# Cross-attention score bias: double-buffered transposed queries, with the negated row maxima placed into them by DMA

A Trainium2 kernel in raw Bass, reviewed for correctness before it was run.

## The reference

~~~python
import numpy as np
import jax
import jax.numpy as jnp
def _softmax(x, axis=-1):
    return jax.nn.softmax(x, axis=axis)
def _gelu(x):
    return jax.nn.gelu(x, approximate=True)
def _silu(x):
    return jax.nn.silu(x)
def _sigmoid(x):
    return jax.nn.sigmoid(x)
def _layernorm(x, axis=-1, eps=1e-05):
    m = jnp.mean(x, axis=axis, keepdims=True)
    v = jnp.var(x, axis=axis, keepdims=True)
    return (x - m) / jnp.sqrt(v + eps)
def _scatter_add(tgt, idx, src, axis=0):
    return tgt.at[idx].add(src)
def _segment_sum(src, seg, n):
    return jax.ops.segment_sum(src, seg, n)
kernel_name = 'mk_decoder_postln_d1_seqx_r4_b943f8'
def setup_inputs(seed: int=0):
    np.random.seed(seed)
    _w = jnp.asarray
    def _rec_inputs():
        import jax
        import jax.numpy as jnp
        _rk = jax.random.key(seed)
        x = -1.394e-06 + 0.9999 * jax.random.normal(jax.random.fold_in(_rk, 1), (32, 128, 256), jnp.float32)
        _lenS = 128 - jax.random.randint(jax.random.fold_in(_rk, 7), (32,), 0, max(1, 128 // 4) + 1, jnp.int32)
        _lenS2 = 128 - jax.random.randint(jax.random.fold_in(_rk, 8), (32,), 0, max(1, 128 // 4) + 1, jnp.int32)
        _ctx_1024P = jax.random.normal(jax.random.fold_in(_rk, 11), (32, 16, 256), jnp.float32)
        _ctx_1024c = jax.random.dirichlet(jax.random.fold_in(_rk, 511), 0.3 * jnp.ones((16,), jnp.float32), (32, 128))
        _ctx_1024t = jnp.einsum('bsk,bkd->bsd', _ctx_1024c, _ctx_1024P)
        _ctx_1024t = _ctx_1024t * jax.lax.rsqrt(jnp.mean(jnp.square(_ctx_1024t)) + 1e-12) * 0.953939
        ctx_1024 = -0.000292821 + 1.00034 * (_ctx_1024t + 0.3 * jax.random.normal(jax.random.fold_in(_rk, 611), (32, 128, 256), jnp.float32))
        return (x, ctx_1024)
    x, ctx_1024 = _rec_inputs()
    def _L0_attn_setup():
        import jax, jax.numpy as jnp
        import numpy as np
        import math
        H = 16
        EPS = 1e-06
        def _apply_kernel(x, orf):
            m, d_k = orf.shape
            proj = jnp.einsum('bhld,md->bhlm', x, orf) / d_k ** 0.25
            norm = jnp.sum(x * x, axis=-1, keepdims=True) / (2.0 * math.sqrt(d_k))
            return (jnp.exp(proj - norm) + EPS) / math.sqrt(m)
        key = jax.random.key(seed)
        ks = jax.random.split(key, 10)
        B, L, D, m = (4, 1024, 256, 64)
        d_k = D // H
        s = 1.0 / math.sqrt(D)
        return {'x': jax.random.normal(ks[0], (B, L, D), jnp.float32), 'Wq': jax.random.normal(ks[1], (D, D), jnp.float32) * s, 'bq': jax.random.normal(ks[2], (D,), jnp.float32) * s, 'Wk': jax.random.normal(ks[3], (D, D), jnp.float32) * s, 'bk': jax.random.normal(ks[4], (D,), jnp.float32) * s, 'Wv': jax.random.normal(ks[5], (D, D), jnp.float32) * s, 'bv': jax.random.normal(ks[6], (D,), jnp.float32) * s, 'Wo': jax.random.normal(ks[7], (D, D), jnp.float32) * s, 'bo': jax.random.normal(ks[8], (D,), jnp.float32) * s, 'orf': jax.random.normal(ks[9], (m, d_k), jnp.float32)}
    _L0_attn_all = _L0_attn_setup()
    _L0_attn_in = {k: v for k, v in _L0_attn_all.items() if k in ('Wq', 'bq', 'Wk', 'bk', 'Wv', 'bv', 'Wo', 'bo', 'orf')}
    del _L0_attn_all
    def _L0_xattn_setup():
        import jax, jax.numpy as jnp
        import numpy as np
        N_HEADS = 16
        D_EMBED = 256
        D_HEAD = D_EMBED // N_HEADS
        B, S = (2, 512)
        key = jax.random.key(seed)
        ks = jax.random.split(key, 6)
        k = jax.random.normal(ks[0], (B, S, D_EMBED), dtype=jnp.float32)
        q = jax.random.normal(ks[1], (B, S, D_EMBED), dtype=jnp.float32)
        v = jax.random.normal(ks[2], (B, S, D_EMBED), dtype=jnp.float32)
        scale = 1.0 / np.sqrt(D_HEAD)
        Wk = jax.random.normal(ks[3], (D_HEAD, D_HEAD), dtype=jnp.float32) * scale
        Wq = jax.random.normal(ks[4], (D_HEAD, D_HEAD), dtype=jnp.float32) * scale
        Wv = jax.random.normal(ks[5], (D_HEAD, D_HEAD), dtype=jnp.float32) * scale
        return {'k': k, 'q': q, 'v': v, 'Wk': Wk, 'Wq': Wq, 'Wv': Wv}
    _L0_xattn_all = _L0_xattn_setup()
    _L0_xattn_in = {k: v for k, v in _L0_xattn_all.items() if k in ('Wk', 'Wq', 'Wv')}
    del _L0_xattn_all
    def _L0_ffn_setup():
        import jax, jax.numpy as jnp
        import numpy as np
        HIDDEN = 256
        INNER = 1024
        def _weight_quant(w):
            scale = 1.0 / jnp.clip(jnp.mean(jnp.abs(w)), 1e-05)
            wq = jnp.clip(jnp.round(w * scale), -1.0, 1.0) / scale
            return w + jax.lax.stop_gradient(wq - w)
        def _act_quant(x):
            scale = 127.0 / jnp.clip(jnp.max(jnp.abs(x), axis=-1, keepdims=True), 1e-05)
            xq = jnp.clip(jnp.round(x * scale), -128.0, 127.0) / scale
            return x + jax.lax.stop_gradient(xq - x)
        def _bitlinear(x, w):
            return jnp.einsum('bsi,oi->bso', _act_quant(x), _weight_quant(w))
        key = jax.random.key(seed)
        k0, k1, k2, k3 = jax.random.split(key, 4)
        x = jax.random.normal(k0, (4, 512, HIDDEN), dtype=jnp.float32)
        w_gate = jax.random.normal(k1, (INNER, HIDDEN), dtype=jnp.float32) / np.sqrt(HIDDEN)
        w_up = jax.random.normal(k2, (INNER, HIDDEN), dtype=jnp.float32) / np.sqrt(HIDDEN)
        w_down = jax.random.normal(k3, (HIDDEN, INNER), dtype=jnp.float32) / np.sqrt(INNER)
        return {'x': x, 'w_gate': w_gate, 'w_up': w_up, 'w_down': w_down}
    _L0_ffn_all = _L0_ffn_setup()
    _L0_ffn_in = {k: v for k, v in _L0_ffn_all.items() if k in ('w_gate', 'w_up', 'w_down')}
    del _L0_ffn_all
    return {'x': x, 'ctx_1024': ctx_1024, 'L0_attn_Wq': _L0_attn_in['Wq'], 'L0_attn_bq': _L0_attn_in['bq'], 'L0_attn_Wk': _L0_attn_in['Wk'], 'L0_attn_bk': _L0_attn_in['bk'], 'L0_attn_Wv': _L0_attn_in['Wv'], 'L0_attn_bv': _L0_attn_in['bv'], 'L0_attn_Wo': _L0_attn_in['Wo'], 'L0_attn_bo': _L0_attn_in['bo'], 'L0_attn_orf': _L0_attn_in['orf'], 'L0_xattn_Wk': _L0_xattn_in['Wk'], 'L0_xattn_Wq': _L0_xattn_in['Wq'], 'L0_xattn_Wv': _L0_xattn_in['Wv'], 'L0_ffn_w_gate': _L0_ffn_in['w_gate'], 'L0_ffn_w_up': _L0_ffn_in['w_up'], 'L0_ffn_w_down': _L0_ffn_in['w_down']}
def reference(x, ctx_1024, L0_attn_Wq, L0_attn_bq, L0_attn_Wk, L0_attn_bk, L0_attn_Wv, L0_attn_bv, L0_attn_Wo, L0_attn_bo, L0_attn_orf, L0_xattn_Wk, L0_xattn_Wq, L0_xattn_Wv, L0_ffn_w_gate, L0_ffn_w_up, L0_ffn_w_down):
    import jax
    import jax.numpy as jnp
    def _L0_attn_ref(x, Wq, bq, Wk, bk, Wv, bv, Wo, bo, orf):
        import jax, jax.numpy as jnp
        import numpy as np
        import math
        H = 16
        EPS = 1e-06
        def _apply_kernel(x, orf):
            m, d_k = orf.shape
            proj = jnp.einsum('bhld,md->bhlm', x, orf) / d_k ** 0.25
            norm = jnp.sum(x * x, axis=-1, keepdims=True) / (2.0 * math.sqrt(d_k))
            return (jnp.exp(proj - norm) + EPS) / math.sqrt(m)
        B, L, D = x.shape
        d_k = D // H
        def split(y):
            return y.reshape(B, L, H, d_k).transpose(0, 2, 1, 3)
        q = split(x @ Wq.T + bq)
        k = split(x @ Wk.T + bk)
        v = split(x @ Wv.T + bv)
        q_phi = _apply_kernel(q, orf)
        k_phi = _apply_kernel(k, orf)
        kv = jnp.einsum('bhlm,bhld->bhmd', k_phi, v)
        ksum = jnp.sum(k_phi, axis=2)
        num = jnp.einsum('bhlm,bhmd->bhld', q_phi, kv)
        den = jnp.einsum('bhlm,bhm->bhl', q_phi, ksum)
        out = num / den[..., None]
        out = out.transpose(0, 2, 1, 3).reshape(B, L, D)
        return out @ Wo.T + bo
    def _L0_xattn_ref(k, q, v, Wk, Wq, Wv):
        import jax, jax.numpy as jnp
        import numpy as np
        N_HEADS = 16
        D_EMBED = 256
        D_HEAD = D_EMBED // N_HEADS
        B, S = (2, 512)
        b, s, _ = k.shape
        kh = k.reshape(b, s, N_HEADS, D_HEAD)
        qh = q.reshape(b, s, N_HEADS, D_HEAD)
        vh = v.reshape(b, s, N_HEADS, D_HEAD)
        kh = jnp.einsum('bshd,ed->bshe', kh, Wk)
        qh = jnp.einsum('bshd,ed->bshe', qh, Wq)
        vh = jnp.einsum('bshd,ed->bshe', vh, Wv)
        scores = jnp.einsum('bqhd,bkhd->bhqk', qh, kh) / np.sqrt(D_HEAD).astype(np.float32)
        attn = jax.nn.softmax(scores, axis=-1)
        out = jnp.einsum('bhqk,bkhd->bqhd', attn, vh)
        return out.reshape(b, s, D_EMBED)
    def _L0_ffn_ref(x, w_gate, w_up, w_down):
        import jax, jax.numpy as jnp
        import numpy as np
        HIDDEN = 256
        INNER = 1024
        def _weight_quant(w):
            scale = 1.0 / jnp.clip(jnp.mean(jnp.abs(w)), 1e-05)
            wq = jnp.clip(jnp.round(w * scale), -1.0, 1.0) / scale
            return w + jax.lax.stop_gradient(wq - w)
        def _act_quant(x):
            scale = 127.0 / jnp.clip(jnp.max(jnp.abs(x), axis=-1, keepdims=True), 1e-05)
            xq = jnp.clip(jnp.round(x * scale), -128.0, 127.0) / scale
            return x + jax.lax.stop_gradient(xq - x)
        def _bitlinear(x, w):
            return jnp.einsum('bsi,oi->bso', _act_quant(x), _weight_quant(w))
        gate = jax.nn.silu(_bitlinear(x, w_gate))
        up = _bitlinear(x, w_up)
        return _bitlinear(gate * up, w_down)
    x = _layernorm(x + _L0_attn_ref(x, L0_attn_Wq, L0_attn_bq, L0_attn_Wk, L0_attn_bk, L0_attn_Wv, L0_attn_bv, L0_attn_Wo, L0_attn_bo, L0_attn_orf), axis=-1)
    x = _layernorm(x + _L0_xattn_ref(ctx_1024, x, ctx_1024, L0_xattn_Wk, L0_xattn_Wq, L0_xattn_Wv), axis=-1)
    x = _layernorm(x + _L0_ffn_ref(x, L0_ffn_w_gate, L0_ffn_w_up, L0_ffn_w_down), axis=-1)
    return x
_drawn_inputs = setup_inputs
def setup_inputs(seed=0):
    import zlib
    import numpy as np
    out = dict(_drawn_inputs(seed))
    spreads = {}
    factors = {'L0_attn_bq': 4.901, 'L0_attn_bk': 6.104}
    for name, (base, spread) in spreads.items():
        noise = np.random.default_rng([zlib.crc32(name.encode()), seed]).standard_normal(out[name].shape)
        drawn = base * np.exp(spread * noise) if base else spread * noise
        out[name] = jnp.asarray(drawn.astype(out[name].dtype))
    for name, factor in factors.items():
        out[name] = (out[name] * factor).astype(out[name].dtype)
    return out
~~~

## The kernel before

This version passed the check below.

Parts that the change does not touch are left out, as marked.

~~~python
from contextlib import ExitStack
import concourse.bass as bass
from concourse import mybir
F32 = mybir.dt.float32
F16 = mybir.dt.float16
BF16 = mybir.dt.bfloat16
ACT = mybir.ActivationFunctionType
ALU = mybir.AluOpType
AX = mybir.AxisListType.X
P = 128
H = 16
D = 256
DK = D // H
M = 64
F = 1024
PAIRS = H // 2
DV = DK + 1
PHI_EPS = 1e-6
LN_EPS = 1e-5
QUANT_FLOOR = 1e-5
LEVELS = 127.0
MAGIC = 1.5 * 2.0 ** 23
WSCALE = 256.0
LAGS = 10
FIRST = 14
def decoder_kernel(nc: bass.Bass, x, ctx_in, Wq, bq, Wk, bk, Wv, bv, Wo, bo, orf,
                   xWk, xWq, xWv, w_gate, w_up, w_down, out):
    TILES = x.shape[0]
    assert x.shape == (TILES, P, D) and w_gate.shape == (F, D) and orf.shape == (M, DK)
    with ExitStack() as stack:
        def sb(name, shape, dt=F32):
            return stack.enter_context(nc.sbuf_tensor(name, shape, dt))
        def bank(name):
            return stack.enter_context(nc.psum_tensor(name, [P, 512], F32))
        def sem(name):
            return stack.enter_context(nc.semaphore(name))
# ... lines 37 to 89 left out
        nrm = sb("nrm", [P, H, 2])
        pkA = sb("pkA", [P, H, 4, 32], F16)
        pkAT = sb("pkAT", [P, H, P], F16)
        phq = sb("phq", [P, 2, PAIRS, P])
        phk = sb("phk", [P, H, M + 1])
        vsum = sb("vsum", [P, 4])
        kvT = sb("kvT", [P, 4, M])
        kvm = sb("kvm", [P, PAIRS, 2, DV])
        rden = sb("rden", [P, H])
        att = sb("att", [P, H, DK])
        attT = sb("attT", [P, 2, P])
        xb = sb("xb", [P, 2, D])
        x1 = sb("x1", [P, 2, D])
        cs = sb("cs", [P, 2, D])
        x1T = sb("x1T", [P, 2, P])
        pkT = sb("pkT", [P, H, 4, DK], F16)
        pkC = sb("pkC", [P, H, 4, DK], F16)
        tT = sb("tT", [P, PAIRS, P], F16)
        cT = sb("cT", [P, 2, PAIRS, P], F16)
        ctxv = sb("ctxv", [P, 2, H, 32])
        negm = sb("negm", [P, 2, 64], F16)
        pT = sb("pT", [P, 2, 2, 4, P])
        oxT = sb("oxT", [P, 4, P])
        rsum = sb("rsum", [P, H])
        ox = sb("ox", [P, H, DK])
        x2 = sb("x2", [P, 2, D])
        amax = sb("amax", [P, 1])
        acl = sb("acl", [P, 1])
        arec = sb("arec", [P, 1])
        aq = sb("aq", [P, 1])
# ... lines 120 to 175 left out
        at_x1T = pb[7][:, 0:256]
        at_st0b = pb[7][:, :]
        prep_bank = (pb[0], pb[2])
        qk_pairs = qk[:, :, :].rearrange("p (c h) d -> p c (h d)", h=2)
        w_in, orf_in, xw_in, b_in = (sem(n) for n in ("w_in", "orf_in", "xw_in", "b_in"))
        ffn_in = [sem(f"ffn_in{n}") for n in range(3)]
        ids, masks, zeroed = sem("ids"), sem("masks"), sem("zeroed")
        wsums, wmeans, scales, ternary, ffn_ps, ffn_out = (
            sem(n) for n in ("wsums", "wmeans", "scales", "ternary", "ffn_ps", "ffn_out"))
        rep, prep, prep_ps, prep_ev = sem("rep"), sem("prep"), sem("prep_ps"), sem("prep_ev")
        x_in, r_in, c_in, stored = ([sem(f"{n}{i}") for i in range(2)] for n in ("x_in", "r_in", "c_in", "stored"))
        done = {name: sem("s_" + name) for name in (
            "xhi xlo xb xTp xT qkm vm qk v sq nf nr nhi nlo hi lo phq0 phq1 ephq0 ephq1 phk0 phk1 ephk0 "
            "ephk1 kvs vsm kve kvp kvm nump rd at aTp aT wo ad1 y1 rs1 x1 chi clo vhp vh x1Tp x1T tm "
            "thi tlo s0 s1 m0 m1 mTp mT st0 st1 p0 p1 pv0 pv1 oxT oxp rx oxn ya2 y2 rs2 x2 am ac ar sg "
            "qnt xqf xqTp xqT g0 u0 g1 u1 th0 th1 gl0 hu0 hh0 gl1 hu1 hh1 hx hc hr sd hs hm0 hm1 hq0 "
            "hq1 dn ad3 y3 rs3 ot "
            "stats1 stats2 stats3 ve1 ve2 ve3 nm1 nm2 nm3 pw1 pw2 pw3"
        ).split()}
        moved = {name: [sem(f"s_{name}{i}") for i in range(2)] for name in ("qT", "kT", "cT", "tT", "hqT")}
        def wait_moved(eng, name, t, par, off=0):
            if not isinstance(t, int) or t + off >= 0:
                eng.wait_ge(moved[name][(par + off) % 2], (t + off - (par + off) % 2) * 8 + 16)
        def wait(eng, name, t, off=0):
            v = t + off + 1
            if isinstance(v, int):
                v = min(v, TILES)
            if not isinstance(v, int) or v > 0:
                eng.wait_ge(done[name], v)
        def wait_ahead(eng, t, *producers):
            counts = [t + off + 1 for _, off in producers]
            counts = [v if isinstance(v, int) else eng.to_reg(v) for v in counts]
            eng.wait_ge(ids, 3)
            for (name, _), v in zip(producers, counts):
                if not isinstance(v, int) or v > 0:
                    eng.wait_ge(done[name], v)
        def landed(eng, semaphores, t, par):
            eng.wait_ge(semaphores[par], t * 8 - par * 8 + 16)
        def go(step, i, par, lag):
            t = i - lag
            if not isinstance(t, int) or 0 <= t < TILES:
                step(t, (par + lag) % 2)
        def run(eng, iteration, lags=LAGS, first=FIRST, between={}):
            for i in range(first):
                iteration(i, i % 2)
# ... lines 221 to 229 left out
        def _(sp):
            for n, w in enumerate((Wq, Wk, Wv, Wo)):
                sp.dma_start(wld[:, n, :, :], w.rearrange("(o p) i -> p o i", p=P)).then_inc(w_in, 16)
            for n, b in enumerate((bq, bk, bv)):
                sp.dma_start(bqkv[:, n * D:(n + 1) * D],
                             b.rearrange("(a n) -> a n", a=1).to_broadcast([P, D])).then_inc(b_in, 16)
            sp.dma_start(bob[:, :], bo.rearrange("(a n) -> a n", a=1).to_broadcast([P, D])).then_inc(b_in, 16)
            def load_x(t, par):
                wait(sp, "xlo", t, -2)
                sp.dma_start(xs[:, par, :], x[t]).then_inc(x_in[par], 16)
            def load_r(t, par):
                wait(sp, "xb", t, -2)
                sp.dma_start(xr[:, par, :], x[t]).then_inc(r_in[par], 16)
            def load_c(t, par):
                wait(sp, "clo", t, -2)
                sp.dma_start(cs[:, par, :], ctx_in[t]).then_inc(c_in[par], 16)
            def store(t, par):
                wait(sp, "ot", t)
                sp.dma_start(out[t], ot[:, par, :]).then_inc(stored[par], 16)
            def transpose(o, i, name, par):
                sp.dma_start_transpose(o, i).then_inc(moved[name][par], 16)
            def qT(t, par):
                wait_ahead(sp, t, ("phq0", -1))
                transpose(pkAT[:, 0:PAIRS, :], pkA[:, 0:PAIRS, :, :].rearrange("p c r d -> p (c r d)"), "qT", par)
            def kT(t, par):
                wait_ahead(sp, t, ("lo", 0), ("nlo", 0), ("phk1", -1))
                transpose(pkAT[:, PAIRS:H, :], pkA[:, PAIRS:H, :, :].rearrange("p c r d -> p (c r d)"), "kT", par)
            def cT_(t, par):
                wait_ahead(sp, t, ("clo", 0))
                transpose(cT[:, par, :, :], pkC[:, :, :, :].rearrange("p h r d -> p (h r d)"), "cT", par)
            def tT_(t, par):
                wait_ahead(sp, t, ("tlo", 0), ("st1", -1))
                transpose(tT[:, :, :], pkT[:, :, :, :].rearrange("p h r d -> p (h r d)"), "tT", par)
            def hqT_(t, par):
                wait_ahead(sp, t, ("hq0", 0))
                transpose(hqT[:, :, :], hq[:, :, :].rearrange("p n f -> p (n f)"), "hqT", par)
            def iteration(i, par):
                go(load_c, i, par, 4)
                go(load_x, i, par, 0)
                go(cT_, i, par, 5)
                go(kT, i, par, 2)
                go(hqT_, i, par, 9)
                go(qT, i, par, 2)
                go(tT_, i, par, 5)
                go(load_r, i, par, 3)
                go(store, i, par, 10)
            run(sp, iteration)
            for par in range(2):
                sp.wait_ge(stored[par], 16 * TILES // 2)
        @block.gpsimd
        def _(pool):
            g = nc.gpsimd
            eye = dict(compare_op=ALU.not_equal, fill=1.0, base=0, pattern=[[-1, P]], channel_multiplier=1)
            for m in (idf, idh, idb):
                g.memset(m[:, :], 0.0).then_inc(zeroed, 1)
            g.memset(mask8[:, :], 1.0).then_inc(zeroed, 1)
            g.memset(kvmask[:, :, :, :], 1.0).then_inc(zeroed, 1)
            g.memset(pkT[:, :, :, :], 0.0).then_inc(zeroed, 1)
            g.memset(pkC[:, :, :, :], 0.0).then_inc(zeroed, 1)
            g.memset(ctxv[:, :, :, :], 0.0).then_inc(zeroed, 1)
            g.memset(negm[:, :, :], 0.0).then_inc(zeroed, 1)
# ... lines 291 to 296 left out
            g.memset(pkA[:, :, :, :], 0.0).then_inc(zeroed, 1)
            g.memset(phk[:, :, M:M + 1], PHI_EPS).then_inc(zeroed, 1)
            g.memset(vv[:, :, :, :], 0.0).then_inc(zeroed, 1)
            pool.wait_ge(zeroed, 18)
            for m in (idf, idh, idb):
                g.affine_select(out=m[:, :], in_=m[:, :], **eye).then_inc(ids, 1)
            g.memset(ctxv[:, :, :, DK:DV], 1.0).then_inc(masks, 1)
            g.memset(vv[:, :, :, DK:DV], 1.0).then_inc(masks, 1)
            g.affine_select(out=mask8[:, :], in_=mask8[:, :], compare_op=ALU.is_ge, fill=0.0, base=0,
                            pattern=[[-DK, 8]], channel_multiplier=1).then_inc(masks, 1)
            g.affine_select(out=kvmask[:, :, :, :], in_=kvmask[:, :, :, :], compare_op=ALU.is_ge, fill=0.0, base=0,
                            pattern=[[0, PAIRS], [-64, 2], [0, DV]], channel_multiplier=1).then_inc(masks, 1)
            for par in range(2):
                hot = pkC[:, par:H:2, 2, :]
                g.affine_select(out=hot, in_=hot, compare_op=ALU.not_equal, fill=1.0, base=0,
                                pattern=[[1, PAIRS], [-1, DK]], channel_multiplier=0).then_inc(masks, 1)
            pool.wait_ge(masks, 6)
            g.affine_select(out=mask8[:, :], in_=mask8[:, :], compare_op=ALU.is_ge, fill=0.0, base=DK - 1,
                            pattern=[[DK, 8]], channel_multiplier=-1).then_inc(masks, 1)
            g.affine_select(out=kvmask[:, :, :, :], in_=kvmask[:, :, :, :], compare_op=ALU.is_ge, fill=0.0, base=63,
                            pattern=[[0, PAIRS], [64, 2], [0, DV]], channel_multiplier=-1).then_inc(masks, 1)
            pool.wait_ge(masks, 8)
            pool.wait_ge(b_in, 64)
            def xhi(t, par):
                landed(pool, x_in, t, par)
                wait(pool, "xTp", t, -1)
                g.tensor_tensor(xpk[:, 0, :], xs[:, par, :], onesf[:, 0:1].to_broadcast([P, D]),
                                ALU.mult).then_inc(done["xhi"], 1)
            def xlo(t, par):
                wait(pool, "xhi", t)
                g.tensor_tensor(xpk[:, 1, :], xs[:, par, :], xpk[:, 0, :], ALU.subtract).then_inc(done["xlo"], 1)
            def xb_(t, par):
                landed(pool, r_in, t, par)
                g.tensor_tensor(xb[:, par, :], xr[:, par, :], bob[:, :], ALU.add).then_inc(done["xb"], 1)
            def nf(t, par):
                wait(pool, "sq", t)
                g.tensor_tensor(qk2h[:, :, :], qk2[:, :, 0:DK // 2], qk2[:, :, DK // 2:DK], ALU.add).then_inc(
                    done["nf"], 1)
            def lo(t, par):
                wait(pool, "hi", t)
                g.tensor_tensor(pkA[:, :, 1, :], qk_pairs, pkA[:, :, 0, :], ALU.subtract).then_inc(done["lo"], 1)
            def ya2(t, par):
                wait(pool, "oxn", t)
                g.tensor_tensor(y[1][:, par, :], ox[:, :, :].rearrange("p h d -> p (h d)"), x1[:, par, :],
                                ALU.add).then_inc(done["ya2"], 1)
            def rstd(n, t, par):
                g.tensor_tensor(ve[n - 1][:, :], mv[n - 1][:, par, 1:2], lneps[:, :], ALU.add).then_inc(
                    done[f"ve{n}"], 1)
                g.tensor_tensor(nm[n - 1][:, :], mv[n - 1][:, par, 0:1], mone[:, :], ALU.mult).then_inc(
                    done[f"nm{n}"], 1)
                wait(pool, f"ve{n}", t)
                g.tensor_tensor(rs[n - 1][:, :], ve[n - 1][:, :], mhalf[:, :], ALU.pow).then_inc(done[f"pw{n}"], 1)
                wait(pool, f"nm{n}", t)
                wait(pool, f"pw{n}", t)
                g.tensor_tensor(nmr[n - 1][:, :], nm[n - 1][:, :], rs[n - 1][:, :], ALU.mult).then_inc(
                    done[f"rs{n}"], 1)
            def rs1(t, par):
                wait(pool, "y1", t)
                rstd(1, t, par)
            def rs2(t, par):
                wait(pool, "y2", t)
                rstd(2, t, par)
            def rs3(t, par):
                wait(pool, "y3", t)
                wait(pool, "ot", t, -1)
                rstd(3, t, par)
            def chi(t, par):
                landed(pool, c_in, t, par)
                wait_moved(pool, "cT", t, par, -1)
                c3 = cs[:, par, :].rearrange("p (h d) -> p h d", h=H)
                g.tensor_tensor(pkC[:, :, 0:2, :], c3.unsqueeze(2).to_broadcast([P, H, 2, DK]),
                                onesf[:, 0:1].unsqueeze(2).unsqueeze(3).to_broadcast([P, H, 2, DK]),
                                ALU.mult).then_inc(done["chi"], 1)
            def clo(t, par):
                wait(pool, "chi", t)
                c3 = cs[:, par, :].rearrange("p (h d) -> p h d", h=H)
                g.tensor_tensor(pkC[:, :, 3, :], c3, pkC[:, :, 0, :], ALU.subtract).then_inc(done["clo"], 1)
            def xqf(t, par):
                wait(pool, "qnt", t)
                g.tensor_tensor(xq[:, par, :], xm[:, par, :], nmagic[:, :].to_broadcast([P, D]),
                                ALU.add).then_inc(done["xqf"], 1)
            def hq0(t, par):
                wait(pool, "hm0", t)
                g.tensor_tensor(hq[:, 0, :], hm[:, 0, :], nmagic[:, :].to_broadcast([P, 512]),
                                ALU.add).then_inc(done["hq0"], 1)
            def hq1(t, par):
                wait(pool, "hm1", t)
                g.tensor_tensor(hq[:, 1, :], hm[:, 1, :], nmagic[:, :].to_broadcast([P, 512]),
                                ALU.add).then_inc(done["hq1"], 1)
# ... lines 386 to 402 left out
        def _(act):
# ... lines 404 to 411 left out
            act.dma_start(ffn_ld[:, 2, :].rearrange("p (o i) -> p o i", o=2),
                        w_down.rearrange("(o p) i -> p o i", p=P)).then_inc(ffn_in[2], 16)
            def copy(o, i, name, scale=1.0):
                sc.activation(o, i, ACT.Copy, scale=scale).then_inc(done[name], 1)
            for n in range(4):
                act.wait_ge(prep_ps, n + 1)
                src = pb[n][:, :].rearrange("p (c o) -> p c o", c=2)
                if n < 3:
                    sc.activation(wq_hi[:, :, n * D:(n + 1) * D], src, ACT.Copy, scale=WSCALE).then_inc(prep_ev, 1)
                else:
                    sc.activation(woT[:, :, :], src, ACT.Copy).then_inc(prep_ev, 1)
            def evacuate_ffn(halves):
                for n in halves:
                    act.wait_ge(ffn_ps, n + 1)
                    src = prep_bank[n % 2][:, :].bitcast(BF16)
                    if n < 4:
                        sc.activation((gateT, upT)[n // 2][:, n % 2, :], src, ACT.Copy).then_inc(ffn_out, 1)
                    else:
                        k = 4 * (n - 4)
                        sc.activation(downT[:, k:k + 4, :], src.rearrange("p (c o) -> p c o", c=4),
                                      ACT.Copy).then_inc(ffn_out, 1)
            def evacuate_gate():
                evacuate_ffn((0, 1))
# ... lines 435 to 439 left out
            def sq(t, par):
                wait(act, "qk", t)
                sc.activation(qk2[:, :, :], qk[:, :, :], ACT.Square).then_inc(done["sq"], 1)
            def hi(t, par):
                wait_moved(act, "qT", t, par, -1)
                wait_moved(act, "kT", t, par, -1)
                copy(pkA[:, :, 0:3:2, :], qk_pairs.unsqueeze(2).to_broadcast([P, H, 2, 32]), "hi")
            def layernorm_apply(n, par, o, name):
# ... lines 448 to 462 left out
            def features(o, i, name, parts=4):
                sc.activation(o, i.rearrange("p (c t) -> p c t", c=parts), ACT.Exp, scale=0.5).then_inc(done[name], 1)
            def ephq0(t, par):
                wait(act, "phq0", t)
# ... lines 467 to 473 left out
            def ephk1(t, par):
                wait(act, "phk1", t)
                features(phk[:, PAIRS:H, 0:M], at_phk1, "ephk1", PAIRS)
            def aT(t, par):
                wait(act, "aTp", t)
                copy(attT[:, :, :], at_aT.rearrange("p (c t) -> p c t", c=2), "aT")
            def x1T_(t, par):
                wait(act, "x1Tp", t)
                copy(x1T[:, :, :], at_x1T.rearrange("p (c t) -> p c t", c=2), "x1T")
            def thi(t, par):
                wait(act, "tm", t)
                copy(pkT[:, :, 0:4:3, :],
                     at_t.rearrange("p (h d) -> p h d", h=H).unsqueeze(2).to_broadcast([P, H, 2, DK]), "thi")
            def vh(t, par):
                wait(act, "vhp", t)
                copy(ctxv[:, par, :, 0:DK], at_vh.rearrange("p (h d) -> p h d", h=H), "vh", 1.0 / WSCALE)
            def mT(t, par):
                wait(act, "mTp", t)
                for p in (0, 64):
                    last = sc.activation(tT[p + 32:p + 48, :, :],
                                         at_mT.bitcast(F16)[p + 32:p + 48, :].unsqueeze(1).to_broadcast(
                                             [DK, PAIRS, P]), ACT.Copy)
                last.then_inc(done["mT"], 1)
            def softmax_exp(grp, even, odd, name):
                sc.activation(pT[:, grp, 0, :, :], even.rearrange("p (c t) -> p c t", c=4), ACT.Exp, scale=0.25)
                sc.activation(pT[:, grp, 1, :, :], odd.rearrange("p (c t) -> p c t", c=4), ACT.Exp,
                              scale=0.25).then_inc(done[name], 1)
            def p0(t, par):
                wait(act, "st0", t)
                softmax_exp(0, at_st0a, at_st0b, "p0")
            def p1(t, par):
                wait(act, "st1", t)
                softmax_exp(1, at_st1a, at_st1b, "p1")
            def oxT_(t, par):
                wait(act, "pv1", t)
                copy(oxT[:, :, :], at_pv.rearrange("p (c t) -> p c t", c=4), "oxT")
            def xqT_(t, par):
                wait(act, "xqTp", t)
                copy(xqT[:, :, :], at_xq.bitcast(BF16).rearrange("p (c t) -> p c t", c=2), "xqT")
            def th0(t, par):
                wait(act, "g0", t)
                wait(act, "sg", t)
                sc.activation(th[:, 0, :], at_g0, ACT.Tanh, scale=sgate[:, par:par + 1]).then_inc(done["th0"], 1)
            def th1(t, par):
                wait(act, "g1", t)
                sc.activation(th[:, 1, :], at_g1, ACT.Tanh, scale=sgate[:, par:par + 1]).then_inc(done["th1"], 1)
            def hm0(t, par):
                sc.activation(hm[:, 0, :], hh[:, 0, :], ACT.Copy, bias=MAGIC,
# ... lines 522 to 526 left out
            def iteration(i, par):
# ... lines 528 to 541 left out
                go(x1T_, i, par, 5)
                go(mT, i, par, 6)
                go(sq, i, par, 1)
                go(thi, i, par, 5)
                go(ot_, i, par, 10)
                go(x2_, i, par, 7)
                go(p0, i, par, 6)
                go(p1, i, par, 6)
                go(xT_, i, par, 0)
            run(act, iteration, between={1: (evacuate_gate,), 2: (evacuate_rest,)})
        @block.vector
        def _(dve):
            v = nc.vector
            dve.wait_ge(orf_in, 16)
            v.tensor_copy(orf_rep[:, :, :], orf_ld[:, :].unsqueeze(1).to_broadcast([M, 6, DK])).then_inc(rep, 1)
            dve.wait_ge(xw_in, 48)
            v.tensor_copy(xwq_rep[:, :, :], xw_ld[:, 0, :].unsqueeze(1).to_broadcast([DK, 8, DK])).then_inc(rep, 1)
            v.tensor_copy(xwv_rep[:, :, :], xw_ld[:, 2, :].unsqueeze(1).to_broadcast([DK, 8, DK])).then_inc(rep, 1)
            dve.wait_ge(masks, 8)
            v.tensor_reduce(mask2[:, :], mask8[:, :].rearrange("p (s h) -> p h s", h=2), AX, ALU.add).then_inc(prep, 1)
            v.tensor_reduce(maskhi[:, :], mask8[:, :].rearrange("p (j s) -> p j s", j=2)[:, :, 0:4:3], AX,
                            ALU.add).then_inc(prep, 1)
            dve.wait_ge(prep, 2)
            for n in range(3):
                dve.wait_ge(prep_ev, n + 1)
                cols = slice(n * D, (n + 1) * D)
                v.scalar_tensor_tensor(wq_lo[:, :, cols], pb[n][:, :].rearrange("p (c o) -> p c o", c=2), WSCALE,
                                       wq_hi[:, :, cols], ALU.mult, ALU.subtract).then_inc(rep, 1)
            dve.wait_ge(prep_ps, 5)
            v.tensor_tensor(orf_blk[:, :, :], pb[4][0:96, 0:M].unsqueeze(1).to_broadcast([96, 2, M]),
                            mask2[0:96, :].unsqueeze(2).to_broadcast([96, 2, M]), ALU.mult).then_inc(prep, 1)
            dve.wait_ge(prep, 3)
            v.tensor_copy(orf_hi[:, :, :], orf_blk[:, :, :]).then_inc(prep, 1)
# ... lines 575 to 580 left out
            v.tensor_tensor(gblk[:, :, :], pb[4][:, 64:64 + DK].unsqueeze(1).to_broadcast([P, 8, DK]),
                            mask8[:, :].unsqueeze(2).to_broadcast([P, 8, DK]), ALU.mult).then_inc(prep, 1)
            wvT = pb[4][:, 96:96 + DK]
            v.tensor_scalar(wv_hi[:, :], wvT, WSCALE, None, ALU.mult).then_inc(prep, 1)
# ... lines 585 to 587 left out
            v.tensor_tensor(wv_a[:, :, :], wv_hi[:, :].unsqueeze(1).to_broadcast([P, 2, DK]),
                            maskhi[:, :].unsqueeze(2).to_broadcast([P, 2, DK]), ALU.mult).then_inc(prep, 1)
            v.tensor_tensor(wv_b[:, :, :], wv_lo[:, :].unsqueeze(1).to_broadcast([P, 2, DK]),
                            mask8[:, 1:8:4].unsqueeze(2).to_broadcast([P, 2, DK]), ALU.mult).then_inc(prep, 1)
            dve.wait_ge(prep, 12)
            v.tensor_tensor(wvp[:, :, :], wv_a[:, :, :], wv_b[:, :, :], ALU.add).then_inc(prep, 1)
            for n in range(3):
                dve.wait_ge(ffn_in[n], 16)
                v.tensor_reduce(wsum[:, n:n + 1], ffn_ld[:, n, :], AX, ALU.add,
                                apply_absolute_value=True).then_inc(wsums, 1)
            def ffn_scales():
                dve.wait_ge(wmeans, 1)
# ... lines 600 to 639 left out
            def nhi(t, par):
                wait_moved(dve, "qT", t, par, -1)
                wait_moved(dve, "kT", t, par, -1)
                wait(dve, "nr", t)
                v.tensor_copy(norm_hi, nrm[:, :, :]).then_inc(done["nhi"], 1)
# ... lines 645 to 655 left out
            def kvm_(t, par):
                wait(dve, "kvp", t)
                v.tensor_tensor(kvm[:, :, :, :],
                                at_kv.rearrange("p (c e) -> p c e", e=32)[:, :, 0:DV].unsqueeze(2).to_broadcast(
                                    [P, PAIRS, 2, DV]), kvmask[:, :, :, :], ALU.mult).then_inc(done["kvm"], 1)
            heads = at_num.rearrange("p (h d) -> p h d", h=H)
            def rd(t, par):
                wait(dve, "nump", t)
                v.reciprocal(rden[:, :], heads[:, :, DK]).then_inc(done["rd"], 1)
            def at(t, par):
                wait(dve, "rd", t)
                v.tensor_tensor(att[:, :, :], heads[:, :, 0:DK],
                                rden[:, :].unsqueeze(2).to_broadcast([P, H, DK]), ALU.mult).then_inc(done["at"], 1)
            def layernorm_stats(n, t, par):
                v.bn_stats(st[n - 1][:, :], y[n - 1][:, par, :]).then_inc(done[f"stats{n}"], 1)
# ... lines 671 to 680 left out
            def ad1(t, par):
                wait(dve, "wo", t)
                wait(dve, "xb", t)
                v.tensor_tensor(y[0][:, par, :], at_wo, xb[:, par, :], ALU.add).then_inc(done["ad1"], 1)
            def tlo(t, par):
                wait(dve, "thi", t)
                v.tensor_tensor(pkT[:, :, 1, :], at_t.rearrange("p (h d) -> p h d", h=H), pkT[:, :, 0, :],
                                ALU.subtract).then_inc(done["tlo"], 1)
            def maxima(grp, even, odd, name):
                cols = slice(32 + 4 * grp, 36 + 4 * grp)
                v.tensor_reduce(negm[:, 0, cols], even.rearrange("p (c t) -> p c t", c=4), AX, ALU.max, negate=True)
                v.tensor_reduce(negm[:, 1, cols], odd.rearrange("p (c t) -> p c t", c=4), AX, ALU.max,
                                negate=True).then_inc(done[name], 1)
            def m0(t, par):
                wait(dve, "s0", t)
# ... lines 696 to 703 left out
            def oxn(t, par):
                wait(dve, "rx", t)
                v.tensor_tensor(ox[:, :, :], o4[:, :, 0:DK],
                                rsum[:, :].unsqueeze(2).to_broadcast([P, H, DK]), ALU.mult).then_inc(done["oxn"], 1)
            def am(t, par):
                wait(dve, "x2", t)
                v.tensor_reduce(amax[:, :], x2[:, par, :], AX, ALU.max, apply_absolute_value=True).then_inc(
                    done["am"], 1)
            def ac(t, par):
# ... lines 713 to 731 left out
            def hidden_max(n):
                v.tensor_reduce(hmax2[:, n:n + 1], hh[:, n, :], AX, ALU.max, apply_absolute_value=True).then_inc(
                    done[f"hh{n}"], 1)
            def gl0(t, par):
# ... lines 736 to 814 left out
        def _(pe):
            T = nc.tensor
# ... lines 817 to 821 left out
                        last = T.transpose(pb[n][:, c * D + o * P:c * D + (o + 1) * P],
                                           wld[:, n, o, c * P:(c + 1) * P], idf[:, :])
                last.then_inc(prep_ps, 1)
            pe.wait_ge(rep, 3)
            T.transpose(pb[4][0:96, 0:M], orf_rep[:, :, :].rearrange("m r d -> m (r d)"), idf[0:M, 0:M])
            T.matmul(pb[4][:, 64:64 + DK], xwq_rep[:, :, :].rearrange("e r d -> e (r d)"), xw_ld[:, 1, :],
                     start=True, stop=True)
            T.transpose(pb[4][:, 96:96 + DK], xwv_rep[:, :, :].rearrange("e r d -> e (r d)"),
                        idf[0:DK, 0:DK]).then_inc(prep_ps, 1)
            pe.wait_ge(prep_ev, 4)
            pe.wait_ge(prep, 13)
            pe.wait_ge(rep, 6)
            pe.wait_ge(masks, 8)
            def ffn_means():
                pe.wait_ge(wsums, 3)
                T.matmul(prep_bank[0][:, 0:3], onesf[:, :], wsum[:, :], start=True, stop=True).then_inc(wmeans, 1)
            def transpose_ffn(halves):
                for n in halves:
                    pe.wait_ge(ternary, 3 * (n // 2) + 3)
                    if n >= 2:
                        pe.wait_ge(ffn_out, n - 1)
                    dst = prep_bank[n % 2][:, :].bitcast(BF16)
                    for k in range(8):
                        if n < 4:
                            src = ffn_q[:, n // 2, k * D + (n % 2) * P:k * D + (n % 2 + 1) * P]
                        else:
                            src = ffn_q[:, 2, (k % 2) * F + (4 * (n - 4) + k // 2) * P:
                                        (k % 2) * F + (4 * (n - 4) + k // 2 + 1) * P]
# ... lines 850 to 880 left out
            def features_q(o, n, name):
                T.matmul(o, orf_pair, pkAT[:, 4 * n:4 * n + 4, :].rearrange("p c t -> p (c t)"),
                         start=True, stop=True).then_inc(done[name], 1)
            def features_k(o, n, name):
                for k in range(4):
# ... lines 886 to 891 left out
            def phq1(t, par):
                wait_moved(pe, "qT", t, par)
                wait(pe, "xT", t, 2)
                features_q(at_phq1, 1, "phq1")
            def phk0(t, par):
                wait_moved(pe, "kT", t, par)
                wait(pe, "p1", t, -4)
                wait(pe, "v", t, 1)
# ... lines 900 to 943 left out
            def tm(t, par):
                wait(pe, "x1T", t)
                wait(pe, "kve", t, 2)
                for k in range(2):
                    last = T.matmul(at_t[:, k * P:(k + 1) * P], x1T[:, k, :],
                                    gblk[:, :, :].rearrange("p b d -> p (b d)"), start=True, stop=True)
                last.then_inc(done["tm"], 1)
            def vhp(t, par):
                wait(pe, "ephq0", t, 3)
                for k in range(PAIRS):
                    last = T.matmul(at_vh[:, 32 * k:32 * k + 32], cT[:, par, k, :],
                                    wvp[:, :, :].rearrange("p j e -> p (j e)"), start=True, stop=True)
                last.then_inc(done["vhp"], 1)
            def s0(t, par):
                wait_moved(pe, "tT", t, par)
                wait_moved(pe, "cT", t, par)
                wait(pe, "ad1", t, 1)
                for k in range(4):
                    T.matmul(at_s0a[:, k * P:(k + 1) * P], tT[0:64, k, :], cT[0:64, par, k, :], start=True, stop=True)
                    last = T.matmul(at_s0b[:, k * P:(k + 1) * P], tT[64:128, k, :], cT[64:128, par, k, :],
                                    start=True, stop=True)
                last.then_inc(done["s0"], 1)
            def s1(t, par):
                wait(pe, "ephk1", t, 3)
                wait(pe, "at", t, 2)
                for k in range(4):
                    T.matmul(at_s1a[:, k * P:(k + 1) * P], tT[0:64, 4 + k, :], cT[0:64, par, 4 + k, :],
                             start=True, stop=True)
                    last = T.matmul(at_s1b[:, k * P:(k + 1) * P], tT[64:128, 4 + k, :], cT[64:128, par, 4 + k, :],
                                    start=True, stop=True)
                last.then_inc(done["s1"], 1)
            def mTp(t, par):
                wait(pe, "m1", t)
                T.transpose(at_mT.bitcast(F16), negm[:, :, :].rearrange("p e h -> p (e h)"),
                            idh[:, :]).then_inc(done["mTp"], 1)
            def st0(t, par):
                wait(pe, "mT", t)
                wait(pe, "hu1", t, -2)
                for k in range(4):
                    T.matmul(at_st0a[:, k * P:(k + 1) * P], cT[0:64, par, k, :], tT[0:64, k, :], start=True, stop=True)
                    last = T.matmul(at_st0b[:, k * P:(k + 1) * P], cT[64:128, par, k, :], tT[64:128, k, :],
                                    start=True, stop=True)
                last.then_inc(done["st0"], 1)
            def st1(t, par):
                wait(pe, "v", t, 5)
                for k in range(4):
                    T.matmul(at_st1a[:, k * P:(k + 1) * P], cT[0:64, par, 4 + k, :], tT[0:64, 4 + k, :],
                             start=True, stop=True)
                    last = T.matmul(at_st1b[:, k * P:(k + 1) * P], cT[64:128, par, 4 + k, :], tT[64:128, 4 + k, :],
                                    start=True, stop=True)
                last.then_inc(done["st1"], 1)
            def weigh(grp, par, name):
                for k in range(4):
                    for odd in range(2):
                        h = 8 * grp + 2 * k + odd
                        j, q = h % 4, h // 4
                        last = T.matmul(at_pv[32 * j:32 * j + 32, q * P:(q + 1) * P], ctxv[:, par, h, :],
                                        pT[:, grp, odd, k, :], start=True, stop=True)
                last.then_inc(done[name], 1)
            def pv0(t, par):
                wait(pe, "p0", t)
                wait(pe, "tlo", t, 1)
                weigh(0, par, "pv0")
            def pv1(t, par):
# ... lines 1008 to 1038 left out
            def dn(t, par):
                wait_moved(pe, "hqT", t, par)
                wait(pe, "aT", t, 5)
                for k in range(8):
# ... lines 1043 to 1075 left out
_INS = ["x", "ctx_1024", "L0_attn_Wq", "L0_attn_bq", "L0_attn_Wk", "L0_attn_bk", "L0_attn_Wv", "L0_attn_bv",
        "L0_attn_Wo", "L0_attn_bo", "L0_attn_orf", "L0_xattn_Wk", "L0_xattn_Wq", "L0_xattn_Wv",
        "L0_ffn_w_gate", "L0_ffn_w_up", "L0_ffn_w_down"]
def kernel(**inputs):
# ... lines 1080 to 1085 left out
    for name in _INS:
        a = _np.ascontiguousarray(inputs[name])
        arrays[f"in_{name}_dram"] = a
        args.append(nc.dram_tensor(f"in_{name}_dram", a.shape, _mybir.dt.from_np(a.dtype), kind="ExternalInput").ap())
    args.append(nc.dram_tensor("out_0_dram", inputs["x"].shape, _mybir.dt.float32, kind="ExternalOutput").ap())
# ... lines 1091 to 1094 left out
~~~

## The change

The transposed query pack `tT` gets two slots, so the transpose for the next tile no longer has to wait for the current tile's second score pass. The negated row maxima are no longer broadcast by two ScalarE copies into 16 partitions each of `tT`. One copy takes the transposed maxima to a new buffer `nmT`, and two small DMAs lay the eight rows of each head parity side by side in partitions 32 and 96. The one-hot selector in `pkC` becomes a single column of ones, because each pair's maximum now sits in its own column block of one partition.

~~~diff
--- before.py
+++ after.py
@@ -103,9 +103,10 @@
         cs = sb("cs", [P, 2, D])
         x1T = sb("x1T", [P, 2, P])
         pkT = sb("pkT", [P, H, 4, DK], F16)
         pkC = sb("pkC", [P, H, 4, DK], F16)
-        tT = sb("tT", [P, PAIRS, P], F16)
+        tT = sb("tT", [P, 2, PAIRS, P], F16)
+        nmT = sb("nmT", [P, P], F16)
         cT = sb("cT", [P, 2, PAIRS, P], F16)
         ctxv = sb("ctxv", [P, 2, H, 32])
         negm = sb("negm", [P, 2, 64], F16)
         pT = sb("pT", [P, 2, 2, 4, P])
@@ -191,12 +192,13 @@
             "qnt xqf xqTp xqT g0 u0 g1 u1 th0 th1 gl0 hu0 hh0 gl1 hu1 hh1 hx hc hr sd hs hm0 hm1 hq0 "
             "hq1 dn ad3 y3 rs3 ot "
             "stats1 stats2 stats3 ve1 ve2 ve3 nm1 nm2 nm3 pw1 pw2 pw3"
         ).split()}
-        moved = {name: [sem(f"s_{name}{i}") for i in range(2)] for name in ("qT", "kT", "cT", "tT", "hqT")}
+        moved = {name: [sem(f"s_{name}{i}") for i in range(2)] for name in ("qT", "kT", "cT", "tT", "hqT", "row")}
         def wait_moved(eng, name, t, par, off=0):
             if not isinstance(t, int) or t + off >= 0:
-                eng.wait_ge(moved[name][(par + off) % 2], (t + off - (par + off) % 2) * 8 + 16)
+                each = 32 if name == "row" else 16
+                eng.wait_ge(moved[name][(par + off) % 2], (t + off - (par + off) % 2) * (each // 2) + each)
         def wait(eng, name, t, off=0):
             v = t + off + 1
             if isinstance(v, int):
                 v = min(v, TILES)
@@ -257,10 +259,14 @@
             def cT_(t, par):
                 wait_ahead(sp, t, ("clo", 0))
                 transpose(cT[:, par, :, :], pkC[:, :, :, :].rearrange("p h r d -> p (h r d)"), "cT", par)
             def tT_(t, par):
-                wait_ahead(sp, t, ("tlo", 0), ("st1", -1))
-                transpose(tT[:, :, :], pkT[:, :, :, :].rearrange("p h r d -> p (h r d)"), "tT", par)
+                wait_ahead(sp, t, ("tlo", 0), ("st1", -2))
+                transpose(tT[:, par, :, :], pkT[:, :, :, :].rearrange("p h r d -> p (h r d)"), "tT", par)
+            def row(t, par):
+                wait(sp, "mT", t)
+                for p in (32, 96):
+                    sp.dma_start(tT[p:p + 1, par, :, :], nmT[p:p + PAIRS, :]).then_inc(moved["row"][par], 16)
             def hqT_(t, par):
                 wait_ahead(sp, t, ("hq0", 0))
                 transpose(hqT[:, :, :], hq[:, :, :].rearrange("p n f -> p (n f)"), "hqT", par)
             def iteration(i, par):
@@ -269,8 +275,9 @@
                 go(cT_, i, par, 5)
                 go(kT, i, par, 2)
                 go(hqT_, i, par, 9)
                 go(qT, i, par, 2)
+                go(row, i, par, 6)
                 go(tT_, i, par, 5)
                 go(load_r, i, par, 3)
                 go(store, i, par, 10)
             run(sp, iteration)
@@ -305,18 +312,15 @@
             g.affine_select(out=mask8[:, :], in_=mask8[:, :], compare_op=ALU.is_ge, fill=0.0, base=0,
                             pattern=[[-DK, 8]], channel_multiplier=1).then_inc(masks, 1)
             g.affine_select(out=kvmask[:, :, :, :], in_=kvmask[:, :, :, :], compare_op=ALU.is_ge, fill=0.0, base=0,
                             pattern=[[0, PAIRS], [-64, 2], [0, DV]], channel_multiplier=1).then_inc(masks, 1)
-            for par in range(2):
-                hot = pkC[:, par:H:2, 2, :]
-                g.affine_select(out=hot, in_=hot, compare_op=ALU.not_equal, fill=1.0, base=0,
-                                pattern=[[1, PAIRS], [-1, DK]], channel_multiplier=0).then_inc(masks, 1)
-            pool.wait_ge(masks, 6)
+            g.memset(pkC[:, :, 2, 0:1], 1.0).then_inc(masks, 1)
+            pool.wait_ge(masks, 5)
             g.affine_select(out=mask8[:, :], in_=mask8[:, :], compare_op=ALU.is_ge, fill=0.0, base=DK - 1,
                             pattern=[[DK, 8]], channel_multiplier=-1).then_inc(masks, 1)
             g.affine_select(out=kvmask[:, :, :, :], in_=kvmask[:, :, :, :], compare_op=ALU.is_ge, fill=0.0, base=63,
                             pattern=[[0, PAIRS], [64, 2], [0, DV]], channel_multiplier=-1).then_inc(masks, 1)
-            pool.wait_ge(masks, 8)
+            pool.wait_ge(masks, 7)
             pool.wait_ge(b_in, 64)
             def xhi(t, par):
                 landed(pool, x_in, t, par)
                 wait(pool, "xTp", t, -1)
@@ -488,13 +492,10 @@
                 wait(act, "vhp", t)
                 copy(ctxv[:, par, :, 0:DK], at_vh.rearrange("p (h d) -> p h d", h=H), "vh", 1.0 / WSCALE)
             def mT(t, par):
                 wait(act, "mTp", t)
-                for p in (0, 64):
-                    last = sc.activation(tT[p + 32:p + 48, :, :],
-                                         at_mT.bitcast(F16)[p + 32:p + 48, :].unsqueeze(1).to_broadcast(
-                                             [DK, PAIRS, P]), ACT.Copy)
-                last.then_inc(done["mT"], 1)
+                wait_moved(act, "row", t, par, -1)
+                copy(nmT[:, :], at_mT.bitcast(F16), "mT")
             def softmax_exp(grp, even, odd, name):
                 sc.activation(pT[:, grp, 0, :, :], even.rearrange("p (c t) -> p c t", c=4), ACT.Exp, scale=0.25)
                 sc.activation(pT[:, grp, 1, :, :], odd.rearrange("p (c t) -> p c t", c=4), ACT.Exp,
                               scale=0.25).then_inc(done[name], 1)
@@ -556,9 +557,9 @@
             v.tensor_copy(orf_rep[:, :, :], orf_ld[:, :].unsqueeze(1).to_broadcast([M, 6, DK])).then_inc(rep, 1)
             dve.wait_ge(xw_in, 48)
             v.tensor_copy(xwq_rep[:, :, :], xw_ld[:, 0, :].unsqueeze(1).to_broadcast([DK, 8, DK])).then_inc(rep, 1)
             v.tensor_copy(xwv_rep[:, :, :], xw_ld[:, 2, :].unsqueeze(1).to_broadcast([DK, 8, DK])).then_inc(rep, 1)
-            dve.wait_ge(masks, 8)
+            dve.wait_ge(masks, 7)
             v.tensor_reduce(mask2[:, :], mask8[:, :].rearrange("p (s h) -> p h s", h=2), AX, ALU.add).then_inc(prep, 1)
             v.tensor_reduce(maskhi[:, :], mask8[:, :].rearrange("p (j s) -> p j s", j=2)[:, :, 0:4:3], AX,
                             ALU.add).then_inc(prep, 1)
             dve.wait_ge(prep, 2)
@@ -830,9 +831,9 @@
                         idf[0:DK, 0:DK]).then_inc(prep_ps, 1)
             pe.wait_ge(prep_ev, 4)
             pe.wait_ge(prep, 13)
             pe.wait_ge(rep, 6)
-            pe.wait_ge(masks, 8)
+            pe.wait_ge(masks, 7)
             def ffn_means():
                 pe.wait_ge(wsums, 3)
                 T.matmul(prep_bank[0][:, 0:3], onesf[:, :], wsum[:, :], start=True, stop=True).then_inc(wmeans, 1)
             def transpose_ffn(halves):
@@ -958,39 +959,39 @@
                 wait_moved(pe, "tT", t, par)
                 wait_moved(pe, "cT", t, par)
                 wait(pe, "ad1", t, 1)
                 for k in range(4):
-                    T.matmul(at_s0a[:, k * P:(k + 1) * P], tT[0:64, k, :], cT[0:64, par, k, :], start=True, stop=True)
-                    last = T.matmul(at_s0b[:, k * P:(k + 1) * P], tT[64:128, k, :], cT[64:128, par, k, :],
+                    T.matmul(at_s0a[:, k * P:(k + 1) * P], tT[0:64, par, k, :], cT[0:64, par, k, :], start=True, stop=True)
+                    last = T.matmul(at_s0b[:, k * P:(k + 1) * P], tT[64:128, par, k, :], cT[64:128, par, k, :],
                                     start=True, stop=True)
                 last.then_inc(done["s0"], 1)
             def s1(t, par):
                 wait(pe, "ephk1", t, 3)
                 wait(pe, "at", t, 2)
                 for k in range(4):
-                    T.matmul(at_s1a[:, k * P:(k + 1) * P], tT[0:64, 4 + k, :], cT[0:64, par, 4 + k, :],
+                    T.matmul(at_s1a[:, k * P:(k + 1) * P], tT[0:64, par, 4 + k, :], cT[0:64, par, 4 + k, :],
                              start=True, stop=True)
-                    last = T.matmul(at_s1b[:, k * P:(k + 1) * P], tT[64:128, 4 + k, :], cT[64:128, par, 4 + k, :],
+                    last = T.matmul(at_s1b[:, k * P:(k + 1) * P], tT[64:128, par, 4 + k, :], cT[64:128, par, 4 + k, :],
                                     start=True, stop=True)
                 last.then_inc(done["s1"], 1)
             def mTp(t, par):
                 wait(pe, "m1", t)
                 T.transpose(at_mT.bitcast(F16), negm[:, :, :].rearrange("p e h -> p (e h)"),
                             idh[:, :]).then_inc(done["mTp"], 1)
             def st0(t, par):
-                wait(pe, "mT", t)
+                wait_moved(pe, "row", t, par)
                 wait(pe, "hu1", t, -2)
                 for k in range(4):
-                    T.matmul(at_st0a[:, k * P:(k + 1) * P], cT[0:64, par, k, :], tT[0:64, k, :], start=True, stop=True)
-                    last = T.matmul(at_st0b[:, k * P:(k + 1) * P], cT[64:128, par, k, :], tT[64:128, k, :],
+                    T.matmul(at_st0a[:, k * P:(k + 1) * P], cT[0:64, par, k, :], tT[0:64, par, k, :], start=True, stop=True)
+                    last = T.matmul(at_st0b[:, k * P:(k + 1) * P], cT[64:128, par, k, :], tT[64:128, par, k, :],
                                     start=True, stop=True)
                 last.then_inc(done["st0"], 1)
             def st1(t, par):
                 wait(pe, "v", t, 5)
                 for k in range(4):
-                    T.matmul(at_st1a[:, k * P:(k + 1) * P], cT[0:64, par, 4 + k, :], tT[0:64, 4 + k, :],
+                    T.matmul(at_st1a[:, k * P:(k + 1) * P], cT[0:64, par, 4 + k, :], tT[0:64, par, 4 + k, :],
                              start=True, stop=True)
-                    last = T.matmul(at_st1b[:, k * P:(k + 1) * P], cT[64:128, par, 4 + k, :], tT[64:128, 4 + k, :],
+                    last = T.matmul(at_st1b[:, k * P:(k + 1) * P], cT[64:128, par, 4 + k, :], tT[64:128, par, 4 + k, :],
                                     start=True, stop=True)
                 last.then_inc(done["st1"], 1)
             def weigh(grp, par, name):
                 for k in range(4):
~~~

## The check

The check is the build for the chip, then a run in the instruction-level simulator with its race detector on. The run must end, and the outputs must be finite and agree with the reference within bounds. The ways it can end:

A. it passes
B. a data race: two accesses to the same memory (SBUF, PSUM or DRAM) that nothing orders, a PSUM bank conflict among them
C. a semaphore race: a wait that different increments can meet, or an increment or clear that is not ordered with a wait and can change what the wait sees
D. deadlock or hang: instructions wait on each other for ever, whether the build finds the cycle, the simulator stops, or the run times out
E. NaN or inf turns up in an output or on the way
F. wrong values: finite, but they differ from the reference by more than the check allows
G. a read of memory that was never written or still holds another tile's data, or an access out of bounds
H. the build refuses the kernel: no space, an operand or instruction that the hardware rules do not allow, or a check of the builder such as low-precision accumulation
I. the chip stops the program with an error

## The review, before the run

**Layout and values.** `pkC[:, :, 2, 0:1]` set to 1 becomes partition 32 (even heads) and 96 (odd heads) of `cT`. Partitions 33–47 and 97–111 stay zero there. `maxima` writes `negm` columns 32 + 4·grp + k, so after the transpose row 32+c holds pair c's even head and row 96+c its odd head. `nmT[p:p + PAIRS, :]` in row order fills `tT[p:p + 1, par, :, :]` as pair c, token. This matches the old selection. The r=2 slots of `pkT` are zero, so `s0` and `s1` still see no bias. Safe.

**Uninitialised reads.** The transpose fills all 128 rows of `at_mT`, and one copy fills all of `nmT`. The transpose DMA fills each `tT` slot. Safe.

**`masks`.** There are two memsets and two selects, then the `pkC` memset (5), then two more selects (7). The Pool, DVE and PE waits all moved to 7. The `pkC` memset follows `pool.wait_ge(zeroed, 18)`. Safe.

**`row` counts.** Two DMAs of 16 make 32 per tile on the parity's semaphore. The wait is (t − par)·16 + 32: 32 for t=0 and 1, 64 for t=2 and 3. Only the full sum is awaited, so a partial count from either DMA cannot satisfy it. `mT(t+1)` waits for `row(t)`, so two trips do not overlap. About 154 semaphores are declared.

**`nmT` reuse.** `wait_moved(act, "row", t, par, -1)` orders the rewrite after the previous DMA read. Safe.

**`tT`.**
- `row(t)` follows `mT(t)`, `mTp(t)` and `m1(t)`, so both first-pass score groups have finished reading.
- `st0` waits for `row`, and `st1` follows on PE.
- `tT_` reuses a slot after `("st1", -2)`, and that `st1` itself followed its row DMA. Safe.

**`at_mT` bank.** `st0` no longer waits for `mT` directly. The row DMA is issued after SP waited for `mT`, so the order carries over.

**Deadlock.** In iteration i, `row(i-6)` stands before `tT_(i-5)`. The latter already needed `thi(i-5)`, which ScalarE runs after `mT(i-6)`, so SP is not held longer than before. The new edge is PE's `st0(i-6)` waiting for SP to get past `kT`, `hqT_` and `qT`. `ephq0` and `hm0` are not in the visible tail of ScalarE's list, so they precede `mT`. That puts `phq0` before `st0`. A stall could come if Pool reached `hq0` or `lo` only after work that PE does behind `st0`. ScalarE runs `ot_` and `x2_` before `p0`, which argues against that.

**Least trusted place: `cT_`.** It waits only for `("clo", 0)`, yet it overwrites the `cT` slot read by `st1(t-2)`. The old `tT_(t-1)`, earlier on SP, waited for exactly that `st1(t-2)`. It now waits for `st1(t-3)`, so the direct order is gone.

What remains is Pool's order before `clo(i-5)`. ScalarE ran `p1(i-7)`, which waits for `st1(i-7)`, at the end of iteration i−1. Any Pool operation that waits on iteration-i ScalarE or PE work therefore carries the order: `lo`, `nf`, `hq0`, `hq1`, `rs1`, `ya2`, `rs2`, and probably `rs3`. Only `chi` and `clo` placed ahead of all of them would expose a race. The Pool list is not shown, so this is likely closed but not proven.

**Build.** The row DMA pairs a [1, 8, 128] destination with an [8, 128] source. Element counts agree and each side takes its partitions from dim 0, but a strict shape check would refuse it. `tT` and `nmT` add about 2.3 KiB per partition.

**Numerics.** The same fp16 maxima multiply 1.0, as before.

Chances: A 55, B 22, C 2, D 7, E 1, F 2, G 1, H 9, I 1.

Forecast: A

## The result

The version failed with a data race.

~~~text
RaceCondition: Single-core race (core 0)
WRITE(cT) without proper synchronization with prior op READ(cT) which is PE instruction #349, but this WRITE is only synchronized with PE instructions through #346. The current op is SDMA packets on HWDGE queue of SP (qSPDynamicHW) engines 0,1,2,3,4,5,6,7,8,9,10,11,12,13,14,15 (#40 on engine 0).
Prior Instruction I-4320 :  PE Matmult wait:S[s_row0]>=32 out=[dt.float32@bank0_set:[[512, 128], [1, 128]]] in=[dt.float16@tT_set:[[2048, 64], [1, 128]], dt.float16@cT_set:[[2048, 64], [1, 128]]] start_tensor_calc=True stop_tensor_calc=True tile_size=(64, 128) tile_position=(0, 0) 
Current Instruction I-141 :  SP DmaTransposeAnt wait:S[s_clo]>=3 out=[dt.float16@cT_set:[[2048, 128], [128, 8], [1, 128]]] in=[dt.float16@pkC_set:[[1024, 128], [1, 1024]]] tile_src_rows=16 tile_src_cols=128  update:S[s_cT0]+=16
~~~

## The repair

A later version passed the same check. Against the failing version:

~~~diff
--- before.py
+++ after.py
@@ -251,19 +251,19 @@
             def transpose(o, i, name, par):
                 sp.dma_start_transpose(o, i).then_inc(moved[name][par], 16)
             def qT(t, par):
                 wait_ahead(sp, t, ("phq0", -1))
                 transpose(pkAT[:, 0:PAIRS, :], pkA[:, 0:PAIRS, :, :].rearrange("p c r d -> p (c r d)"), "qT", par)
             def kT(t, par):
                 wait_ahead(sp, t, ("lo", 0), ("nlo", 0), ("phk1", -1))
                 transpose(pkAT[:, PAIRS:H, :], pkA[:, PAIRS:H, :, :].rearrange("p c r d -> p (c r d)"), "kT", par)
             def cT_(t, par):
-                wait_ahead(sp, t, ("clo", 0))
+                wait_ahead(sp, t, ("clo", 0), ("st1", -2))
                 transpose(cT[:, par, :, :], pkC[:, :, :, :].rearrange("p h r d -> p (h r d)"), "cT", par)
             def tT_(t, par):
                 wait_ahead(sp, t, ("tlo", 0), ("st1", -2))
                 transpose(tT[:, par, :, :], pkT[:, :, :, :].rearrange("p h r d -> p (h r d)"), "tT", par)
             def row(t, par):
                 wait(sp, "mT", t)
                 for p in (32, 96):
                     sp.dma_start(tT[p:p + 1, par, :, :], nmT[p:p + PAIRS, :]).then_inc(moved["row"][par], 16)
             def hqT_(t, par):
~~~

## Why

**The fault.** `cT` has two slots. `cT_(t)` writes slot `t % 2` and waits only for `wait_ahead(sp, t, ("clo", 0))`. The readers that must be finished with that slot are the PE passes of tile t−2, and `st0` and `st1` are the score passes that read it again after the maxima are known.

Before the change a neighbour supplied the order. `tT` had one slot, so `tT_` waited for `("st1", -1)`. In SP's loop, `tT_` has lag 5 and so does `cT_`. Hence `tT_(i-6)`, in iteration i−1, waited for `st1(i-7)`, and the next iteration's `cT_(i-5)` came later on the same queue. That is `st1` of exactly the tile whose `cT` slot is being overwritten.

The change doubles `tT` and relaxes its wait to `("st1", -2)`. This is right for `tT`: a slot is now reused two tiles later. But `tT_(i-6)` now covers only `st1(i-8)`. The `tT_(i-5)` that waits for `st1(i-7)` stands after `cT_(i-5)` in the SP list. Nothing was added to `cT_`.

**The message, counted out.**
- The write waits for `S[s_clo]>=3`. `wait_ahead` waits for t + 0 + 1, so t = 2. The update to `s_cT0` agrees: parity 0.
- The read waits for `S[s_row0]>=32`. `wait_moved` gives (t − par)·16 + 32, which is 32 on the parity-0 semaphore only for t = 0; tile 2 would need 64. So it is the first matmul of `st0(0)`, which reads `cT[0:64, 0, 0, :]`.
- Between them on SP, `tT_(1)` once waited for `st1` ≥ 1. With −2 the count is 1 − 2 + 1 = 0, and `wait_ahead` skips a count that is not positive. So that tile has no `st1` wait at all.

This is the first time a `cT` slot is used again. SP does wait for `mT(0)` before `row(0)`, but `mT(0)`'s own wait on PE reaches only up to `mTp(0)`, which comes before `st0(0)`. The tool reports that the write is ordered with PE only through #346, while the read is #349. Whatever else SP had waited for, through `clo` or `tlo` included, did not reach `st0(0)`.

**The repair.** It changes one line: `wait_ahead(sp, t, ("clo", 0), ("st1", -2))` in `cT_`. For t = 2 this waits for `st1` ≥ 1. `st1` signals on its last matmul and relies on PE order behind `st0`, whose `row` wait it does not repeat. The TensorE page says matmuls start and complete in program order, so this count covers `st0(0)` too. This cures the fault: the overwrite now waits for the readers themselves, and no longer depends on a wait that protects another buffer.

The wait adds no visible cycle. `st1(i-7)` needs `row(i-7)`, which SP issues in iteration i−1, before `cT_(i-5)` in iteration i. The version with this line passed the same check.

The repair leaves the rest of the change as it was: the second `tT` slot, `nmT`, the two row DMAs and their count of 32, the `pkC` column of ones, and the `masks` counts. None of these needed changing.

**Not settled.** Which PE instruction #346 is, and where `chi` and `clo` stand in Pool's loop, cannot be read off, since those lines are left out. The tool shows only that Pool's order did not close the gap. Going back to `("st1", -1)` in `tT_` should also restore the order, at the price of the overlap that the second slot buys (not run).

## On a chip

It could do harm on a chip: if the transpose lands before PE has read the slot, the score matmuls take tile 2's context in place of tile 0's and the attention can come out finite and wrong. This rests on the tool's report that nothing orders the two, and on the architecture overview, by which the engines run in parallel and are ordered only through semaphores; whether the timing ever allows it was not run.

## The review in hindsight

The review found the fault and then let it go. It named `cT_` as the least trusted place and said that the old `tT_(t-1)` waited for exactly `st1(t-2)`, now `st1(t-3)`, "so the direct order is gone." That is the cause, and B was given 22. The forecast was still A.

The step that went wrong is the one from "Any Pool operation that waits on iteration-i ScalarE or PE work therefore carries the order" to "likely closed but not proven". It assumed that Pool runs `clo(i-5)` in iteration i, behind such an operation. Lag 5 is SP's lag for `cT_`; `load_c` has lag 4, so nothing shown excludes `clo` running an iteration earlier.

The visible code gave no ground for closing the doubt. `chi` waits for `c_in` and for the previous `cT` move, and `clo` waits for `chi`. None of these waits is shown to reach `st0`, `st1`, `p0` or `p1` of tile t−2. With a required wait removed and no printed line in its place, the doubt should have decided the letter.

The rest held: the `row` counts, `masks`, `nmT` reuse, the `tT` slots and the value layout were judged safe, and the repaired version passed with them unchanged.

## What to carry to other kernels

When a buffer gets a second slot and its wait is relaxed, list everything that the old wait also ordered, above all later instructions on the same queue that overwrite other buffers. For each buffer used again, look for a wait by its writer on the buffer's last reader on each engine, or count out the trip that supplies one. If the order had come only from a neighbour's wait, give the writer its own wait, as the repair did. A possible order through lines that have not been read does not close a gap.
